# A change to a kernel

A Trainium2 kernel in raw Bass. Each change is traced through the code before it is run; then its result is given, and at the end why.

## The inputs

From the reference program:

~~~python
kernel_name = 'mk_conv_preact_d2_conv_nchw96_d9cb63'
~~~

The reference program's inputs, by name, type and shape:

~~~text
x: float32 [4, 96, 48, 48]
L0_conv_w1: float32 [192, 96]
L0_conv_b1: float32 [192]
L0_conv_w2: float32 [96, 192]
L0_conv_b2: float32 [96]
L0_conv_ln_w: float32 [96]
L0_conv_ln_b: float32 [96]
L1_conv_in_proj_w: float32 [384, 96]
L1_conv_conv_w: float32 [192, 1, 3, 3]
L1_conv_conv_b: float32 [192]
L1_conv_x_proj_w: float32 [4, 38, 192]
L1_conv_dt_proj_w: float32 [4, 192, 6]
L1_conv_dt_proj_b: float32 [4, 192]
L1_conv_A_log: float32 [4, 192, 16]
L1_conv_Ds: float32 [4, 192]
L1_conv_ln_g: float32 [192]
L1_conv_ln_b: float32 [192]
L1_conv_c1_w: float32 [384, 192, 1, 1]
L1_conv_c1_b: float32 [384]
L1_conv_bn1_g: float32 [384]
L1_conv_bn1_b: float32 [384]
L1_conv_bn1_m: float32 [384]
L1_conv_bn1_v: float32 [384]
L1_conv_c2_w: float32 [384, 1, 3, 3]
L1_conv_c2_b: float32 [384]
L1_conv_bn2_g: float32 [384]
L1_conv_bn2_b: float32 [384]
L1_conv_bn2_m: float32 [384]
L1_conv_bn2_v: float32 [384]
L1_conv_c3_w: float32 [96, 384, 1, 1]
L1_conv_c3_b: float32 [96]
L1_conv_se1_w: float32 [48, 96]
L1_conv_se1_b: float32 [48]
L1_conv_se2_w: float32 [96, 48]
L1_conv_se2_b: float32 [96]
~~~

## The kernel

This version passes the check below. Parts that the changes do not touch are left out, as marked.

~~~python
from contextlib import ExitStack
import concourse.bass as bass
from concourse import mybir
BATCH, C, H, W = 4, 96, 48, 48
L = H * W
E = 192
NSTATE = 16
RANK = 6
TOPK = 8
HALF_WIN = 6
ROWS = 8
CH = ROWS * W
NCH = L // CH
TQ_Y, TQ_X = 8, 16
KEY_Y, KEY_X = TQ_Y + 2 * HALF_WIN, TQ_X + 2 * HALF_WIN
KEYS = KEY_Y * KEY_X
KC = 4 * KEY_X
NKC = KEYS // KC
NT_Y, NT_X = H // TQ_Y, W // TQ_X
TILES = NT_Y * NT_X
PADW = W + 2
PADN = PADW * PADW
QS = 6
PC = L // 3
PC_CUTS = [(0, 512), (512, PC - 512)]
RUNS = 3 * QS
PIECES = RUNS * NSTATE
RING = 8
BLOCK = 4
Y_BANK, B_BANK, C_BANK = 0, 2, (4, 6)
DT_AT = 4
LN_1E12 = 27.631021115928547
CUB_SCALE = 3 ** -0.5
LOG_MARGIN = 6e-8
NEG = -1e30
XR = 2 * RANK
def key_origin(i, j):
    return (min(max(TQ_Y * i - HALF_WIN, 0), H - KEY_Y), min(max(TQ_X * j - HALF_WIN, 0), W - KEY_X))
def kind(i, n):
    return 0 if i == 0 else (2 if i == n - 1 else 1)
PACK = [("ident", 128), ("gmean", C), ("mean96", C), ("sum96", C), ("mean192", 128),
# ... lines 42 to 47 left out
BACK = [("c1a", 2 * E), ("c1bm", 2 * E), ("c3", 3 * C), ("se1", E // 4), ("se2", E // 2)]
def columns(table):
    at, out = 0, {}
    for name, width in table:
        out[name] = (at, width)
        at += width
    return out, at
PCOL, PWIDTH = columns(PACK)
BCOL, BWIDTH = columns(BACK)
XPM = 96 + XR
XPW = 3 * 4 * XPM
class Signal:
    def __init__(self, ctx, nc, name, per=1):
        self.sem = ctx.enter_context(nc.semaphore(name))
        self.per = per
    def at(self, b, k=None):
        return b * self.per + (self.per if k is None else k)
def build(nc, x, pack, back, xpw, masks, maskq, sels, out):
    f32, bf16 = mybir.dt.float32, mybir.dt.bfloat16
    ALU, ACT, AX = mybir.AluOpType, mybir.ActivationFunctionType, mybir.AxisListType
    with ExitStack() as ctx:
        def sb(name, shape, dt=f32):
            return ctx.enter_context(nc.sbuf_tensor(name, shape, dt))
        def sig(name, per=1):
            return Signal(ctx, nc, name, per)
        PK = sb("packed_weights", [128, PWIDTH])
        SEL = sb("state_selectors", [96, 3 * NSTATE * 128], bf16)
        MQ = sb("window_query_rows", [24, 128], bf16)
        X1 = sb("x_after_layer0", [C, L])
        XS = [sb(f"scan_input_{g}", [128, L]) for g in range(3)]
        PBC = sb("b_c_split_rows", [96, 4, L], bf16)
        RD = sb("dt_rows", [32 + XR, L])
        U = sb("work", [128, 5 * L + 2 * RING * PC + L])
        TW = sb("softplus_w", [128, L])
        TL = sb("softplus_l", [128, L])
        SM = sb("small", [128, 128])
        CARRY = sb("scan_state", [128, NSTATE])
        NA = sb("neg_a", [128, QS * NSTATE])
        PS = ctx.enter_context(nc.psum_tensor("psum", [128, 8, 512], f32))
        def w(name, rows=128, lo=0, n=None):
            at, width = PCOL[name]
            return PK[0:rows, at + lo:at + lo + (width - lo if n is None else n)]
        def wb(name, rows=128, lo=0, n=None):
            at, width = BCOL[name]
            return TW[0:rows, at + lo:at + lo + (width - lo if n is None else n)]
        def u(at, width=L, rows=128):
            return U[0:rows, at:at + width]
        def two_banks(bank):
            return PS[:, bank:bank + 2, :].rearrange("p a n -> p (a n)")[:, 0:PC]
        def piece_at(r):
            q, i = divmod(r, 3)
            return (2 - i if q % 2 else i) * PC
        def chunked(ap):
            return ap.rearrange("p (a b) -> p a b", b=CH)
        def image(ap):
            return ap.rearrange("p (h w) -> p h w", w=W)
        def image_t(ap):
            return ap.rearrange("p (w h) -> p h w", h=H)
        def ps6(rows, lo=0):
            return PS[lo:lo + rows, 0:NCH, 0:CH]
        def ps_rows(rows, lo=0):
            return ps6(rows, lo).rearrange("p a (r w) -> p a r w", w=W)
        def interior(pad):
            v = pad.rearrange("p (h w) -> p h w", w=PADW)[:, 1:1 + H, 1:1 + W]
            return v.rearrange("p (a r) w -> p a r w", r=ROWS)
        def one(name, rows=C, at=0):
            return w(name, rows, at, 1)
        def small(k, rows=C, n=1):
            return SM[0:rows, k:k + n]
        BN_STATS = 0
        MV, VC, DM, MG, STD, RSTD = 36, 38, 39, 40, 42, 44
# ... lines 119 to 121 left out
        CT = 104
        EPS5, ONE, CUBB, CUBC, LEAST = 120, 121, 122, 123, 124
        XG, XN, XL, SQ, NR, DD = (k * L for k in range(6))
        HID = [3 * L, 4 * L]
        at = 6 * L
# ... lines 127 to 131 left out
        assert at <= 11 * L
        def tb(name, t, rows=128):
            a, width = tile_at[name]
            return u(a + (t % 2) * width, width, rows)
        MK = PBC[0:24, 0:3, :].rearrange("p a n -> p (a n)")[:, 0:9 * KEYS]
        X0 = XS[0][0:C, :]
        FG = 0
        PAD = [L, L + PADN]
        FDIAG = L + 2 * PADN
        ACC = FDIAG + 9 * 128
        R1 = ACC + L
        T2 = R1 + L
        XP = T2 + L // 2
        assert XP + XPW <= 11 * L
        mid = u(T2, L // 2, 96).bitcast(bf16)
        G = [k * PC for k in range(RING)]
        A = [(RING + k) * PC for k in range(RING)]
        top = 2 * RING * PC
        DL = [top, top + L]
        CS = [top + 2 * L, top + 3 * L]
        UX = top + 4 * L
        YS = top + 5 * L
        YA, YB, SA, SBQ, SD = (k * L for k in range(5))
        PAD2 = [5 * L + k * PADN for k in range(3)]
        ZG = PAD2[2] + PADN
        BDIAG = ZG + L
        assert BDIAG + 9 * 128 <= 6 * L + 2 * RING * PC
        MIX = [4 * L, 3 * L, 2 * L]
        T3, OUT = 0, L
# ... lines 161 to 178 left out
                                        "agg_psum", "enhanced"))
        hid_psum, hid_ready, ffn_psum, x1_part, x1_ready = (sig(n, p) for n, p in (
            ("hidden_psum", 2), ("hidden", 2), ("ffn_psum", 1), ("x1_partial", 1), ("x1", 1)))
        pad_zero, fdiag, xi_psum, xi_pad, conv_psum, xs_ready = (sig(n, p) for n, p in (
            ("pads_zero", 1), ("conv_diag", 1), ("xi_psum", 2), ("xi_padded", 2), ("conv_psum", 1),
            ("scan_inputs", 4)))
        xp_psum, hi_ready, r1_ready, mid_ready, mid_moved, lo_ready, rd_ready = (sig(n, p) for n, p in (
            ("x_proj_psum", 4), ("split_hi", 4), ("split_rest", 4), ("split_mid", 4), ("split_mid_moved", 4),
            ("split_lo", 4), ("dt_rows_ready", 2)))
        dt_psum, dt_sb, sp_abs, sp_exp, sp_square, sp_ln, sp_quad, sp_cubic, sp_log1p, dlt_ready, cs_ready, \
            ux_ready = (sig(n, p) for n, p in (
                ("dt_psum", QS * 3), ("dt_raw", QS * 3), ("softplus_abs", QS), ("softplus_exp", QS),
                ("softplus_square", QS), ("softplus_ln", QS), ("softplus_quadratic", QS), ("softplus_cubic", QS),
                ("softplus_log1p", QS), ("dlt", QS), ("dlt_cumsum", QS), ("dlt_x", QS)))
        a_ready, g_ready, gu_ready, b_full, b_used, scanned, carried, c_full, ch_ready, y_added = (
# ... lines 194 to 210 left out
        LOADS = 3 * 16
        CONSTS = 2
        def alone(eng, *waits):
            for signal, count in waits:
                eng.wait_ge(signal.sem, count)
            eng.sem_inc(settled[eng.engine].sem, 1)
        block = ctx.enter_context(nc.Block())
        @block.sync
        def _(sp):
# ... lines 220 to 222 left out
            with sp.Fori(0, BATCH) as b:
                alone(sp, (batch_free, batch_free.at(b)))
                sp.dma_start(X0, x[bass.ds(b * C, C), :]).then_inc(x_in.sem, 16)
                sp.dma_start(MK, masks).then_inc(mask_in.sem, 16)
                sp.wait_ge(x1_ready.sem, x1_ready.at(b))
                sp.dma_start(u(XP, XPW), xpw).then_inc(xpw_in.sem, 16)
                sp.wait_ge(y_out.sem, y_out.at(b))
                sp.dma_start(TW[:, 0:BWIDTH], back).then_inc(back_in.sem, 16)
                alone(sp, (out_ready, out_ready.at(b)))
                sp.dma_start(out[bass.ds(b * C, C), :], u(OUT, L, C)).then_inc(stored.sem, 16)
# ... lines 233 to 236 left out
        def _(pool):
# ... lines 238 to 241 left out
            with pool.Fori(0, BATCH) as b:
                xn_img, xg_img = image(u(XN, L, C)), image(u(XG, L, C))
                def copies(t):
                    i, j = divmod(t, NT_X)
                    ky, kx = key_origin(i, j)
                    alone(pool, *([(kt_psum, kt_psum.at(b, t - 1))] if t >= 2 else []))
                    nc.gpsimd.tensor_copy(tb("query", t, C).rearrange("p (h w) -> p h w", w=TQ_X),
                                          xn_img[:, TQ_Y * i:TQ_Y * (i + 1), TQ_X * j:TQ_X * (j + 1)])\
                        .then_inc(q_ready.sem, 1)
                    nc.gpsimd.tensor_copy(tb("keys", t, C).rearrange("p (h w) -> p h w", w=KEY_X),
                                          xg_img[:, ky:ky + KEY_Y, kx:kx + KEY_X]).then_inc(k_ready.sem, 1)
                pool.wait_ge(xn_ready.sem, xn_ready.at(b))
                copies(0)
                for t in range(TILES):
                    if t + 1 < TILES:
                        copies(t + 1)
                    pool.wait_ge(exp2_ready.sem, exp2_ready.at(b, t + 1))
                    nc.gpsimd.tensor_tensor(tb("wts", t), tb("exp", t), tb("wts", t), ALU.subtract)\
                        .then_inc(wts_ready.sem, 1)
                alone(pool, (x1_ready, x1_ready.at(b)))
                nc.gpsimd.memset(u(PAD[0], 2 * PADN), 0.0).then_inc(pad_zero.sem, 1)
                for k in range(4):
                    alone(pool, (mid_ready, mid_ready.at(b, k + 1)))
                    nc.gpsimd.tensor_copy(PBC[32:64, k, :], mid[32:64, :]).then_inc(mid_moved.sem, 1)
                def cubic(q):
                    pool.wait_ge(sp_quad.sem, sp_quad.at(b, q + 1))
                    nc.gpsimd.tensor_tensor(TW[:, :], TW[:, :], u(CS[q % 2]), ALU.mult).then_inc(sp_cubic.sem, 1)
                def save_state(r, n):
                    q, i = divmod(r, 3)
                    t = b * PIECES + r * NSTATE + n
                    k = n % RING
                    alone(pool, (scanned, t + 1))
                    last = G[k] + (0 if q % 2 else PC - 1)
                    nc.gpsimd.tensor_copy(CARRY[:, n:n + 1], U[:, last:last + 1]).then_inc(carried.sem, 1)
                cubic(0)
                pending = []
                for r in range(RUNS):
                    q, i = divmod(r, 3)
                    if i == 0:
                        pool.wait_ge(dlt_ready.sem, dlt_ready.at(b, q + 1))
                        if q >= 1:
                            pool.wait_ge(gu_ready.sem, gu_ready.at(b, r * NSTATE))
                        nc.gpsimd.tensor_tensor(u(UX), u(DL[q % 2]), XS[q // 2][:, :], ALU.mult)\
                            .then_inc(ux_ready.sem, 1)
                        pool.wait_ge(ux_ready.sem, ux_ready.at(b, q + 1))
                    if i == 1 and q + 1 < QS:
                        cubic(q + 1)
                    at = piece_at(r)
                    for n in range(NSTATE):
                        t = b * PIECES + r * NSTATE + n
                        pool.wait_ge(g_ready.sem, t + 1)
                        gk = u(G[n % RING], PC)
                        nc.gpsimd.tensor_tensor(gk, gk, u(UX + at, PC), ALU.mult).then_inc(gu_ready.sem, 1)
                        pending.append((r, n))
                        if len(pending) > 3:
# ... lines 297 to 299 left out
                alone(pool, (ys_psum, ys_psum.at(b, 1)))
                nc.gpsimd.memset(u(PAD2[0], 3 * PADN), 0.0).then_inc(pad2_zero.sem, 1)
        @block.scalar
        def _(act):
            f = nc.scalar.activation
            act.wait_ge(loaded.sem, LOADS)
            act.wait_ge(setup_v.sem, 1)
            f(small(CT, 128, 3), w("bn1v"), ACT.Sqrt, bias=small(EPS5, 128)).then_inc(setup_a.sem, 1)
            f(small(CT + 3, 128, 3), w("bn2v"), ACT.Sqrt, bias=small(EPS5, 128)).then_inc(setup_a.sem, 1)
            f(NA[:, :], w("alog"), ACT.Copy, scale=-1.0).then_inc(setup_a.sem, 1)
            act.wait_ge(ready.sem, CONSTS)
            act.wait_ge(setup_a.sem, 3)
            with act.Fori(0, BATCH) as b:
                def group_norm(l):
                    act.wait_ge(gn_var.sem, gn_var.at(b, l + 1))
                    f(small(STD), PS[0:C, 7, 1:2], ACT.Sqrt, bias=small(EPS5)).then_inc(gn_std.sem, 1)
                def inverse_root(dst, src, bias, ln, done):
                    f(chunked(dst), src, ACT.Ln, bias=bias).then_inc(ln.sem, 1)
                    act.wait_ge(ln.sem, ln.at(b))
                    f(dst, dst, ACT.Exp, scale=-0.5).then_inc(done.sem, 1)
                group_norm(0)
                act.wait_ge(xg_ready.sem, xg_ready.at(b, 1))
                f(u(SQ, L, C), u(XG, L, C), ACT.Square).then_inc(sq_ready.sem, 1)
                act.wait_ge(ssq_ready.sem, ssq_ready.at(b))
                inverse_root(u(NR, L, C), ps6(C), small(LEAST), nrm_ln, nrm_inv)
                act.wait_ge(dev_ready.sem, dev_ready.at(b))
                f(u(SQ, L, C), u(DD, L, C), ACT.Square).then_inc(dsq_ready.sem, 1)
                act.wait_ge(lvar_ready.sem, lvar_ready.at(b))
                act.wait_ge(xn_ready.sem, xn_ready.at(b))
                inverse_root(u(NR, L, C), ps6(C), small(EPS5), lvar_ln, linv)
                for t in range(TILES):
                    p = t % 2
                    m8, nm = small(T_M8 + 8 * p, 128, 8), small(T_NM + p, 128)
                    act.wait_ge(m8_ready.sem, m8_ready.at(b, t + 1))
                    f(nm, m8[:, 0:1], ACT.Copy, scale=-1.0).then_inc(nm_ready.sem, 1)
                    act.wait_ge(nm_ready.sem, nm_ready.at(b, t + 1))
                    if t >= 2:
# ... lines 337 to 342 left out
                    f(tb("exp", t).rearrange("p (a n) -> p a n", a=2), PS[:, 2 * p:2 * p + 2, 0:KEYS // 2],
                      ACT.Exp, bias=nm).then_inc(exp_ready.sem, 1)
                    if t >= 2:
                        act.wait_ge(wt_psum.sem, wt_psum.at(b, t - 1))
                    f(tb("wts", t), tb("rest", t), ACT.Exp, bias=nm).then_inc(exp2_ready.sem, 1)
                    act.wait_ge(kt_psum.sem, kt_psum.at(b, t + 1))
                    if t >= 2:
                        act.wait_ge(agg_psum.sem, agg_psum.at(b, t - 1))
                    f(tb("keysT", t, KC), PS[0:KC, 6, 0:NKC * C], ACT.Copy).then_inc(kt_sb.sem, 1)
                for k in range(2):
                    act.wait_ge(hid_psum.sem, hid_psum.at(b, k + 1))
                    f(chunked(u(HID[k], L, C)), ps6(C), ACT.Relu, bias=one("b1", C, k)).then_inc(hid_ready.sem, 1)
                group_norm(1)
                act.wait_ge(pad_zero.sem, pad_zero.at(b))
                for k in range(2):
                    act.wait_ge(xi_psum.sem, xi_psum.at(b, k + 1))
                    f(interior(u(PAD[k], PADN)), ps_rows(128), ACT.Copy).then_inc(xi_pad.sem, 1)
                act.wait_ge(fconv.sem, fconv.at(b))
                f(XS[2][0:64, :], u(ACC, L, 64), ACT.Silu, bias=one("convb", 64, 1)).then_inc(xs_ready.sem, 1)
                f(image_t(XS[2][64:128, :]), image(U[64:128, ACC:ACC + L]), ACT.Silu,
                  bias=PK[64:128, PCOL["convb"][0] + 1:PCOL["convb"][0] + 2]).then_inc(xs_ready.sem, 1)
                act.wait_ge(conv_psum.sem, conv_psum.at(b))
                f(chunked(XS[0][:, :]), ps6(128), ACT.Silu, bias=one("convb", 128, 0)).then_inc(xs_ready.sem, 1)
                f(XS[1][:, :].rearrange("p (w a r) -> p a r w", a=NCH, r=ROWS), ps_rows(128), ACT.Silu,
                  bias=one("convb", 128, 0)).then_inc(xs_ready.sem, 1)
                for k in range(4):
                    act.wait_ge(xp_psum.sem, xp_psum.at(b, k + 1))
                    f(chunked(PBC[:, k, :]), ps6(96), ACT.Copy).then_inc(hi_ready.sem, 1)
                    if k % 2 == 0:
                        s = k // 2
                        f(chunked(RD[32 * s:32 * s + XR, :]), ps6(XR, 96), ACT.Copy).then_inc(rd_ready.sem, 1)
                    act.wait_ge(r1_ready.sem, r1_ready.at(b, k + 1))
                    if k >= 1:
                        act.wait_ge(mid_moved.sem, mid_moved.at(b, k))
                        act.wait_ge(lo_ready.sem, lo_ready.at(b, k))
                    f(mid, u(R1, L, 96), ACT.Copy).then_inc(mid_ready.sem, 1)
                def softplus(q):
                    p = q % 2
                    for j in range(3):
                        act.wait_ge(dt_psum.sem, dt_psum.at(b, q * 3 + j + 1))
                        f(u(DL[p] + j * PC, PC), two_banks(C_BANK[j % 2]), ACT.Identity,
                          bias=one("dtb", 128, q)).then_inc(dt_sb.sem, 1)
                    act.wait_ge(dt_sb.sem, dt_sb.at(b, (q + 1) * 3))
                    if q >= 2:
                        act.wait_ge(cs_ready.sem, cs_ready.at(b, q - 1))
                    f(u(CS[p]), u(DL[p]), ACT.Abs).then_inc(sp_abs.sem, 1)
                    act.wait_ge(sp_abs.sem, sp_abs.at(b, q + 1))
                    f(u(CS[p]), u(CS[p]), ACT.Exp, scale=-1.0).then_inc(sp_exp.sem, 1)
                    act.wait_ge(sp_exp.sem, sp_exp.at(b, q + 1))
                    if q >= 1:
                        act.wait_ge(dlt_ready.sem, dlt_ready.at(b, q))
                    f(TW[:, :], u(CS[p]), ACT.Square, bias=small(CUBB, 128), scale=CUB_SCALE)\
                        .then_inc(sp_square.sem, 1)
                    f(TL[:, :], u(CS[p]), ACT.Ln, bias=small(ONE, 128)).then_inc(sp_ln.sem, 1)
                    act.wait_ge(sp_square.sem, sp_square.at(b, q + 1))
                    f(TW[:, :], TW[:, :], ACT.Identity, bias=small(CUBC, 128)).then_inc(sp_quad.sem, 1)
                act.wait_ge(lo_ready.sem, lo_ready.at(b))
                softplus(0)
                for r in range(RUNS):
                    q, i = divmod(r, 3)
                    at = piece_at(r)
                    if i == 0:
                        act.wait_ge(dlt_ready.sem, dlt_ready.at(b, q + 1))
                        act.wait_ge(cs_ready.sem, cs_ready.at(b, q + 1))
                    def decay(n):
                        t = b * PIECES + r * NSTATE + n
                        act.wait_ge(y_added.sem, t + 1)
                        f(u(A[n % RING], PC), u(DL[q % 2] + at, PC), ACT.Exp,
                          scale=NA[:, q * NSTATE + n:q * NSTATE + n + 1]).then_inc(a_ready.sem, 1)
                    def guard(n):
                        t = b * PIECES + r * NSTATE + n
                        act.wait_ge(carried.sem, t + 1)
                        if r * NSTATE + n >= RING:
                            act.wait_ge(ch_ready.sem, ch_ready.at(b, r * NSTATE + n + 1 - RING))
                        f(u(G[n % RING], PC), u(CS[q % 2] + at, PC), ACT.Sigmoid,
                          scale=NA[:, q * NSTATE + n:q * NSTATE + n + 1], bias=small(LNC, 128))\
                            .then_inc(g_ready.sem, 1)
# ... lines 420 to 428 left out
                act.wait_ge(ys_psum.sem, ys_psum.at(b, 1))
                f(chunked(u(YA)), ps6(128), ACT.Identity, bias=small(DSUM, 128)).then_inc(ys_sb.sem, 1)
                act.wait_ge(ys_psum.sem, ys_psum.at(b, 2))
                f(chunked(u(YB, L, 64)), ps6(64), ACT.Identity, bias=small(DSUM + 1, 64)).then_inc(ys_sb.sem, 1)
                act.wait_ge(yd_ready.sem, yd_ready.at(b, 1))
                f(u(SA), u(YA), ACT.Square).then_inc(ysq_ready.sem, 1)
                act.wait_ge(yd_ready.sem, yd_ready.at(b, 2))
                f(u(SBQ, L, 64), u(YB, L, 64), ACT.Square).then_inc(ysq_ready.sem, 1)
                act.wait_ge(yvar_psum.sem, yvar_psum.at(b))
                inverse_root(u(SD), ps6(128), small(EPS5, 128), yvar_ln, yinv)
                act.wait_ge(pad2_zero.sem, pad2_zero.at(b))
                for k in range(3):
                    act.wait_ge(c1_psum.sem, c1_psum.at(b, k + 1))
                    f(interior(u(PAD2[k], PADN)), ps_rows(128), ACT.Relu, bias=small(B1C + k, 128),
                      scale=small(S1 + k, 128)).then_inc(c1_pad.sem, 1)
                for k in range(3):
                    if k < 2:
# ... lines 446 to 461 left out
        def _(pe):
# ... lines 463 to 466 left out
            def plane(lhs_rhs, rows, done, lo=0):
                for c in range(NCH):
                    for k, (lhs, rhs) in enumerate(lhs_rhs):
                        last = mm(PS[lo:lo + rows, c, 0:CH], lhs, rhs(c), start=(k == 0),
                                  stop=(k == len(lhs_rhs) - 1))
                last.then_inc(done.sem, 1)
            def cut(ap):
                return lambda c: ap[:, c * CH:(c + 1) * CH]
            def turned(ap):
                v = ap.rearrange("p (w h) -> p h w", h=H)
                return lambda c: v[:, c * ROWS:(c + 1) * ROWS, :]
            def taps(pad, diag):
                v = pad.rearrange("p (h w) -> p h w", w=PADW)
                return [(diag[:, k * 128:(k + 1) * 128],
                         lambda c, k=k: v[:, c * ROWS + k // 3:c * ROWS + k // 3 + ROWS, k % 3:k % 3 + W])
                        for k in range(9)]
            with pe.Fori(0, BATCH) as b:
                def group_norm(l):
                    pe.wait_ge(gn_mv.sem, gn_mv.at(b, l + 1))
                    mm(PS[0:C, 7, 0:1], w("gmean", C), small(MV), start=True, stop=True).then_inc(gn_mean.sem, 1)
                    pe.wait_ge(gn_vc.sem, gn_vc.at(b, l + 1))
                    mm(PS[0:C, 7, 1:2], w("gmean", C), small(VC), start=True, stop=True).then_inc(gn_var.sem, 1)
# ... lines 489 to 498 left out
                for t in range(TILES + 1):
# ... lines 500 to 514 left out
                    if t >= 1:
# ... lines 516 to 520 left out
                        for k in range(NKC):
                            last = mm(PS[0:KC, 4 + k // 4, (k % 4) * 128:(k % 4) * 128 + 128],
                                      tb("wts", r)[:, k * KC:(k + 1) * KC], tb("diag", r), start=True, stop=True)
                        last.then_inc(wt_psum.sem, 1)
                    if t < TILES:
                        if t >= 1:
                            pe.wait_ge(kt_sb.sem, kt_sb.at(b, t))
                        for k in range(NKC):
                            last = nc.tensor.transpose(PS[0:KC, 6, k * C:(k + 1) * C],
                                                       tb("keys", t, C)[:, k * KC:(k + 1) * KC],
                                                       w("ident", C, 0, C))
                        last.then_inc(kt_psum.sem, 1)
                    if t >= 1:
                        pe.wait_ge(wt_sb.sem, wt_sb.at(b, r + 1))
# ... lines 535 to 537 left out
                        for k in range(NKC):
                            last = mm(PS[0:C, 7, 0:128], tb("keysT", r, KC)[:, k * C:(k + 1) * C],
                                      tb("wtsT", r, KC)[:, k * 128:(k + 1) * 128], start=(k == 0),
                                      stop=(k == NKC - 1))
                        last.then_inc(agg_psum.sem, 1)
                pe.wait_ge(enh_ready.sem, enh_ready.at(b))
                for k in range(2):
# ... lines 545 to 553 left out
                plane([(w("in_b", C), cut(u(FG, L, C)))], 128, xi_psum)
                pe.wait_ge(xi_pad.sem, xi_pad.at(b, 2))
                pe.wait_ge(fdiag.sem, fdiag.at(b))
                plane(taps(u(PAD[0], PADN), u(FDIAG, 9 * 128)), 128, conv_psum)
                pe.wait_ge(xs_ready.sem, xs_ready.at(b, 4))
                pe.wait_ge(xpw_in.sem, b * 16 + 16)
                for k in range(4):
                    m = XPM if k % 2 == 0 else 96
                    if k >= 1:
                        pe.wait_ge(r1_ready.sem, r1_ready.at(b, k))
                        pe.wait_ge(rd_ready.sem, rd_ready.at(b, (k + 1) // 2))
                    plane([(u(XP + (g * 4 + k) * XPM, m), cut(XS[g][:, :])) for g in range(3)], m, xp_psum)
                def dt_product(q, j):
                    g, s = divmod(q, 2)
                    for c0, cw in PC_CUTS:
                        last = mm(PS[:, C_BANK[j % 2] + c0 // 512, 0:cw],
                                  PK[32 * s:32 * s + XR, PCOL["dtw"][0] + g * 128:PCOL["dtw"][0] + (g + 1) * 128],
                                  RD[32 * s:32 * s + XR, j * PC + c0:j * PC + c0 + cw], start=True, stop=True)
                    last.then_inc(dt_psum.sem, 1)
                def broadcast(r, n, which, bank, done):
                    g, s = divmod(r // 3, 2)
                    at = piece_at(r)
                    for c0, cw in PC_CUTS:
                        last = mm(PS[:, bank + c0 // 512, 0:cw],
                                  SEL[:, (g * NSTATE + n) * 128:(g * NSTATE + n + 1) * 128],
                                  PBC[:, 2 * s + which, at + c0:at + c0 + cw], start=True, stop=True)
                    last.then_inc(done.sem, 1)
                pe.wait_ge(rd_ready.sem, rd_ready.at(b))
                pe.wait_ge(lo_ready.sem, lo_ready.at(b))
                pe.wait_ge(mid_moved.sem, mid_moved.at(b))
                for j in range(3):
                    if j == 2:
                        pe.wait_ge(dt_sb.sem, dt_sb.at(b, 1))
                    dt_product(0, j)
                broadcast(0, 0, 0, B_BANK, b_full)
                pe.wait_ge(dt_sb.sem, dt_sb.at(b, 3))
                broadcast(0, 0, 1, C_BANK[0], c_full)
                for r in range(RUNS):
                    q, i = divmod(r, 3)
                    for n in range(NSTATE):
                        t = r * NSTATE + n
                        if t + 1 < PIECES:
# ... lines 596 to 601 left out
                            if i == 0 and q + 1 < QS and 0 <= j < 3:
                                pe.wait_ge(dt_sb.sem, dt_sb.at(b, (q + 1) * 3 + j + 1))
                            broadcast(r1, n1, 1, C_BANK[(t + 1) % 2], c_full)
                        pe.wait_ge(ch_ready.sem, ch_ready.at(b, t + 1))
                        if n == 0 and r >= 1:
                            pe.wait_ge(y_out.sem, y_out.at(b, r))
                        for c0, cw in PC_CUTS:
                            last = mm(PS[:, Y_BANK + c0 // 512, 0:cw], ident,
                                      u(A[n % RING] + c0, cw), start=(n == 0), stop=(n == NSTATE - 1),
                                      skip_group_check=True)
                        last.then_inc(y_added.sem, 1)
                        if i == 0 and q + 1 < QS and DT_AT <= n < DT_AT + 3:
                            dt_product(q + 1, n - DT_AT)
                pe.wait_ge(y_out.sem, y_out.at(b))
                plane([(ident, cut(XS[0][:, :])), (ident, turned(XS[1][:, :]))], 128, ys_psum)
                pe.wait_ge(ys_sb.sem, ys_sb.at(b, 1))
                plane([(ident[:, 0:64], cut(XS[2][:, :])), (ident[:, 64:128], turned(XS[2][:, :]))], 64, ys_psum)
                pe.wait_ge(ys_sb.sem, ys_sb.at(b, 2))
                plane([(w("mean192"), cut(u(YA))), (w("mean192", 64), cut(u(YB, L, 64)))], 128, ymu_psum)
# ... lines 621 to 647 left out
        def _(dve):
# ... lines 649 to 677 left out
            with dve.Fori(0, BATCH) as b:
# ... lines 679 to 705 left out
                dve.wait_ge(linv.sem, linv.at(b))
                v.tensor_tensor(u(XL, L, C), u(DD, L, C), u(NR, L, C), ALU.mult).then_inc(lnorm.sem, 1)
                dve.wait_ge(lnorm.sem, lnorm.at(b))
                v.tensor_scalar(u(XL, L, C), u(XL, L, C), one("ln0w"), one("ln0b"), ALU.mult, ALU.add)\
# ... lines 710 to 712 left out
                for t in range(TILES + 1):
# ... lines 714 to 738 left out
                    if t >= 1:
                        dve.wait_ge(agg_psum.sem, agg_psum.at(b, r + 1))
                        dst = xl_img[:, TQ_Y * i:TQ_Y * (i + 1), TQ_X * j:TQ_X * (j + 1)]
                        v.tensor_tensor(dst, dst, PS[0:C, 7, 0:128].rearrange("p (h w) -> p h w", w=TQ_X),
                                        ALU.add).then_inc(enh_ready.sem, 1)
                dve.wait_ge(enh_ready.sem, enh_ready.at(b))
                dve.wait_ge(ffn_psum.sem, ffn_psum.at(b))
                v.scalar_tensor_tensor(out=chunked(X1[:, :]), in0=ps6(C), scalar=one("b2"), in1=chunked(u(XL, L, C)),
                                       op0=ALU.add, op1=ALU.add).then_inc(x1_part.sem, 1)
                dve.wait_ge(x1_part.sem, x1_part.at(b))
                v.tensor_tensor(X1[:, :], X1[:, :], X0, ALU.add).then_inc(x1_ready.sem, 1)
                dve.wait_ge(x1_ready.sem, x1_ready.at(b))
                def diagonals(at, weights, done):
                    v.tensor_tensor(u(at, 9 * 128).rearrange("p (k m) -> p k m", k=9),
                                    w("ident").unsqueeze(1).broadcast_to([128, 9, 128]),
                                    weights.unsqueeze(2).broadcast_to([128, 9, 128]), ALU.mult)\
                        .then_inc(done.sem, 1)
                def depthwise(acc, pad, weights, lo, tap, done):
                    pv = pad.rearrange("p (h w) -> p h w", w=PADW)
                    for k in range(9):
                        src, wk = pv[:, k // 3:k // 3 + H, k % 3:k % 3 + W], weights[:, k:k + 1]
                        if k == 0:
                            v.tensor_scalar(image(acc), src, wk, None, ALU.mult).then_inc(tap.sem, 1)
                        else:
                            dve.wait_ge(tap.sem, tap.at(b, lo + k))
                            v.scalar_tensor_tensor(out=image(acc), in0=src, scalar=wk, in1=image(acc),
                                                   op0=ALU.mult, op1=ALU.add)\
                                .then_inc(tap.sem if k < 8 else done.sem, 1)
                group_norm(1, X1[:, :], u(FG, L, C))
                diagonals(FDIAG, w("convw", 128, 0, 9), fdiag)
                dve.wait_ge(xi_pad.sem, xi_pad.at(b, 2))
                depthwise(u(ACC), u(PAD[1], PADN), w("convw", 128, 9, 9), 0, ftap, fconv)
                for k in range(4):
                    dve.wait_ge(hi_ready.sem, hi_ready.at(b, k + 1))
                    if k >= 1:
                        dve.wait_ge(mid_ready.sem, mid_ready.at(b, k))
                        dve.wait_ge(lo_ready.sem, lo_ready.at(b, k))
                    v.tensor_tensor(chunked(u(R1, L, 96)), ps6(96), chunked(PBC[:, k, :]), ALU.subtract)\
                        .then_inc(r1_ready.sem, 1)
                    dve.wait_ge(mid_ready.sem, mid_ready.at(b, k + 1))
                    dve.wait_ge(r1_ready.sem, r1_ready.at(b, k + 1))
                    v.tensor_tensor(PBC[64:96, k, :], U[64:96, R1:R1 + L], mid[64:96, :], ALU.subtract)\
                        .then_inc(lo_ready.sem, 1)
                def log1p(q):
                    dve.wait_ge(sp_cubic.sem, sp_cubic.at(b, q + 1))
                    dve.wait_ge(sp_ln.sem, sp_ln.at(b, q + 1))
                    v.scalar_tensor_tensor(out=TL[:, :], in0=TL[:, :], scalar=LOG_MARGIN, in1=TW[:, :],
                                           op0=ALU.add, op1=ALU.min).then_inc(sp_log1p.sem, 1)
                def dlt_and_cumsum(q):
                    p = q % 2
                    dve.wait_ge(sp_log1p.sem, sp_log1p.at(b, q + 1))
                    v.scalar_tensor_tensor(out=u(DL[p]), in0=u(DL[p]), scalar=0.0, in1=TL[:, :],
                                           op0=ALU.max, op1=ALU.add).then_inc(dlt_ready.sem, 1)
                    dve.wait_ge(dlt_ready.sem, dlt_ready.at(b, q + 1))
                    d, o = u(DL[p]), u(CS[p])
                    if q % 2:
                        d, o = d[:, ::-1], o[:, ::-1]
                    v.tensor_tensor_scan(o, d, d, 0.0, ALU.add, ALU.max).then_inc(cs_ready.sem, 1)
                def y_run(r):
                    at = piece_at(r)
                    dve.wait_ge(y_added.sem, b * PIECES + (r + 1) * NSTATE + RING)
                    if r // 3 % 2 == 0:
                        v.tensor_copy(u(YS + at, PC), two_banks(Y_BANK)).then_inc(y_out.sem, 1)
                    else:
                        dve.wait_ge(y_out.sem, y_out.at(b, 3 * (r // 3)))
                        v.tensor_tensor(XS[r // 6][:, at:at + PC], u(YS + at, PC), two_banks(Y_BANK), ALU.add)\
                            .then_inc(y_out.sem, 1)
                log1p(0)
                dlt_and_cumsum(0)
                for r in range(RUNS):
                    q, i = divmod(r, 3)
                    for n in range(NSTATE):
# ... lines 811 to 813 left out
                        dve.wait_ge(b_full.sem, b_full.at(b, t + 1))
                        v.tensor_tensor(gk, gk, two_banks(B_BANK), ALU.mult).then_inc(b_used.sem, 1)
                        dve.wait_ge(b_used.sem, b_used.at(b, t + 1))
                        dve.wait_ge(a_ready.sem, a_ready.at(b, t + 1))
# ... lines 818 to 859 left out
def kernel(**inputs):
# ... lines 861 to 869 left out
    def put(table, arr, name, value, lo=0, row=0):
        value = value.reshape(value.shape[0], -1)
        at, width = table[name]
        assert lo + value.shape[1] <= width
        arr[row:row + value.shape[0], at + lo:at + lo + value.shape[1]] = value
    def P(name, value, lo=0, row=0):
        put(PCOL, pk, name, value, lo, row)
# ... lines 877 to 901 left out
    cw = l1["conv_w"].reshape(E, 9)
# ... lines 903 to 974 left out
    args = [nc.dram_tensor(f"in_{n}", v.shape, mybir.dt.from_np(v.dtype), kind="ExternalInput").ap()
            for n, v in arrays.items()]
    out = nc.dram_tensor("out", (BATCH * C, L), mybir.dt.float32, kind="ExternalOutput").ap()
# ... lines 978 to 981 left out
~~~

## The check

Each version is built for the chip and then run in the instruction-level simulator with its race detector on. The run must end, and the outputs must be finite and agree with the reference within bounds. A version can fail by a data race, a semaphore race, a deadlock, NaN or inf, wrong values, a read of memory that it has not written, or a refusal by the build. The simulator fills memory that was never written with NaN and refuses most reads of bytes that still belong to an earlier tile.

## Change 1, to the kernel above

~~~diff
--- before.py
+++ after.py
@@ -28,6 +28,7 @@
 RING = 8
 BLOCK = 4
 Y_BANK, B_BANK, C_BANK = 0, 2, (4, 6)
+DT_BANK = 6
 DT_AT = 4
 LN_1E12 = 27.631021115928547
 CUB_SCALE = 3 ** -0.5
@@ -101,6 +102,10 @@
             return ap.rearrange("p (a b) -> p a b", b=CH)
         def image(ap):
             return ap.rearrange("p (h w) -> p h w", w=W)
+        def half(h):
+            return slice(h * L // 2, (h + 1) * L // 2)
+        def ps3(rows, h, lo=0):
+            return PS[lo:lo + rows, 3 * h:3 * h + 3, 0:CH]
         def image_t(ap):
             return ap.rearrange("p (w h) -> p h w", h=H)
         def ps6(rows, lo=0):
@@ -139,10 +144,8 @@
         PAD = [L, L + PADN]
         FDIAG = L + 2 * PADN
         ACC = FDIAG + 9 * 128
-        R1 = ACC + L
-        T2 = R1 + L
-        XP = T2 + L // 2
-        assert XP + XPW <= 11 * L
+        R1 = 0
+        T2 = ACC + L
         mid = u(T2, L // 2, 96).bitcast(bf16)
         G = [k * PC for k in range(RING)]
         A = [(RING + k) * PC for k in range(RING)]
@@ -151,6 +154,8 @@
         CS = [top + 2 * L, top + 3 * L]
         UX = top + 4 * L
         YS = top + 5 * L
+        XP = YS
+        assert T2 + L // 2 <= top
         YA, YB, SA, SBQ, SD = (k * L for k in range(5))
         PAD2 = [5 * L + k * PADN for k in range(3)]
         ZG = PAD2[2] + PADN
@@ -182,9 +187,9 @@
         pad_zero, fdiag, xi_psum, xi_pad, conv_psum, xs_ready = (sig(n, p) for n, p in (
             ("pads_zero", 1), ("conv_diag", 1), ("xi_psum", 2), ("xi_padded", 2), ("conv_psum", 1),
             ("scan_inputs", 4)))
-        xp_psum, hi_ready, r1_ready, mid_ready, mid_moved, lo_ready, rd_ready = (sig(n, p) for n, p in (
-            ("x_proj_psum", 4), ("split_hi", 4), ("split_rest", 4), ("split_mid", 4), ("split_mid_moved", 4),
-            ("split_lo", 4), ("dt_rows_ready", 2)))
+        xp_psum, hi_ready, r1_ready, mid_ready, mid_placed, lo_ready, rd_ready = (sig(n, p) for n, p in (
+            ("x_proj_psum", 8), ("split_hi", 8), ("split_rest", 8), ("split_mid", 8), ("split_mid_placed", 8),
+            ("split_lo", 8), ("dt_rows_ready", 4)))
         dt_psum, dt_sb, sp_abs, sp_exp, sp_square, sp_ln, sp_quad, sp_cubic, sp_log1p, dlt_ready, cs_ready, \
             ux_ready = (sig(n, p) for n, p in (
                 ("dt_psum", QS * 3), ("dt_raw", QS * 3), ("softplus_abs", QS), ("softplus_exp", QS),
@@ -260,9 +265,6 @@
                         .then_inc(wts_ready.sem, 1)
                 alone(pool, (x1_ready, x1_ready.at(b)))
                 nc.gpsimd.memset(u(PAD[0], 2 * PADN), 0.0).then_inc(pad_zero.sem, 1)
-                for k in range(4):
-                    alone(pool, (mid_ready, mid_ready.at(b, k + 1)))
-                    nc.gpsimd.tensor_copy(PBC[32:64, k, :], mid[32:64, :]).then_inc(mid_moved.sem, 1)
                 def cubic(q):
                     pool.wait_ge(sp_quad.sem, sp_quad.at(b, q + 1))
                     nc.gpsimd.tensor_tensor(TW[:, :], TW[:, :], u(CS[q % 2]), ALU.mult).then_inc(sp_cubic.sem, 1)
@@ -365,39 +367,60 @@
                 f(chunked(XS[0][:, :]), ps6(128), ACT.Silu, bias=one("convb", 128, 0)).then_inc(xs_ready.sem, 1)
                 f(XS[1][:, :].rearrange("p (w a r) -> p a r w", a=NCH, r=ROWS), ps_rows(128), ACT.Silu,
                   bias=one("convb", 128, 0)).then_inc(xs_ready.sem, 1)
-                for k in range(4):
-                    act.wait_ge(xp_psum.sem, xp_psum.at(b, k + 1))
-                    f(chunked(PBC[:, k, :]), ps6(96), ACT.Copy).then_inc(hi_ready.sem, 1)
-                    if k % 2 == 0:
-                        s = k // 2
-                        f(chunked(RD[32 * s:32 * s + XR, :]), ps6(XR, 96), ACT.Copy).then_inc(rd_ready.sem, 1)
-                    act.wait_ge(r1_ready.sem, r1_ready.at(b, k + 1))
-                    if k >= 1:
-                        act.wait_ge(mid_moved.sem, mid_moved.at(b, k))
-                        act.wait_ge(lo_ready.sem, lo_ready.at(b, k))
-                    f(mid, u(R1, L, 96), ACT.Copy).then_inc(mid_ready.sem, 1)
-                def softplus(q):
+                def raw_dt(q, j, bank):
+                    act.wait_ge(dt_psum.sem, dt_psum.at(b, q * 3 + j + 1))
+                    f(u(DL[q % 2] + j * PC, PC), two_banks(bank), ACT.Identity,
+                      bias=one("dtb", 128, q)).then_inc(dt_sb.sem, 1)
+                def softplus_exp(q):
                     p = q % 2
-                    for j in range(3):
-                        act.wait_ge(dt_psum.sem, dt_psum.at(b, q * 3 + j + 1))
-                        f(u(DL[p] + j * PC, PC), two_banks(C_BANK[j % 2]), ACT.Identity,
-                          bias=one("dtb", 128, q)).then_inc(dt_sb.sem, 1)
                     act.wait_ge(dt_sb.sem, dt_sb.at(b, (q + 1) * 3))
                     if q >= 2:
                         act.wait_ge(cs_ready.sem, cs_ready.at(b, q - 1))
                     f(u(CS[p]), u(DL[p]), ACT.Abs).then_inc(sp_abs.sem, 1)
                     act.wait_ge(sp_abs.sem, sp_abs.at(b, q + 1))
                     f(u(CS[p]), u(CS[p]), ACT.Exp, scale=-1.0).then_inc(sp_exp.sem, 1)
+                def softplus_square(q):
                     act.wait_ge(sp_exp.sem, sp_exp.at(b, q + 1))
                     if q >= 1:
                         act.wait_ge(dlt_ready.sem, dlt_ready.at(b, q))
-                    f(TW[:, :], u(CS[p]), ACT.Square, bias=small(CUBB, 128), scale=CUB_SCALE)\
+                    f(TW[:, :], u(CS[q % 2]), ACT.Square, bias=small(CUBB, 128), scale=CUB_SCALE)\
                         .then_inc(sp_square.sem, 1)
-                    f(TL[:, :], u(CS[p]), ACT.Ln, bias=small(ONE, 128)).then_inc(sp_ln.sem, 1)
                     act.wait_ge(sp_square.sem, sp_square.at(b, q + 1))
                     f(TW[:, :], TW[:, :], ACT.Identity, bias=small(CUBC, 128)).then_inc(sp_quad.sem, 1)
+                def softplus_ln(q):
+                    f(TL[:, :], u(CS[q % 2]), ACT.Ln, bias=small(ONE, 128)).then_inc(sp_ln.sem, 1)
+                def softplus(q):
+                    for j in range(3):
+                        raw_dt(q, j, C_BANK[j % 2])
+                    softplus_exp(q)
+                    softplus_square(q)
+                    softplus_ln(q)
+                for j in range(9):
+                    if j < 8:
+                        k, h = divmod(j, 2)
+                        act.wait_ge(xp_psum.sem, xp_psum.at(b, j + 1))
+                        f(chunked(PBC[:, k, half(h)]), ps3(96, h), ACT.Copy).then_inc(hi_ready.sem, 1)
+                        if k % 2 == 0:
+                            f(chunked(RD[16 * k:16 * k + XR, half(h)]), ps3(XR, h, 96), ACT.Copy)\
+                                .then_inc(rd_ready.sem, 1)
+                    if j >= 1:
+                        k, h = divmod(j - 1, 2)
+                        act.wait_ge(r1_ready.sem, r1_ready.at(b, j))
+                        if j >= 3:
+                            act.wait_ge(lo_ready.sem, lo_ready.at(b, j - 2))
+                        f(mid[64:96, half(h)], U[64:96, R1 + h * L // 2:R1 + (h + 1) * L // 2], ACT.Copy)\
+                            .then_inc(mid_ready.sem, 1)
+                        f(PBC[32:64, k, half(h)], U[32:64, R1 + h * L // 2:R1 + (h + 1) * L // 2], ACT.Copy)\
+                            .then_inc(mid_placed.sem, 1)
+                    if 2 <= j < 5:
+                        raw_dt(0, j - 2, DT_BANK)
+                    if j == 4:
+                        softplus_exp(0)
+                    if j == 5:
+                        softplus_square(0)
+                    if j == 6:
+                        softplus_ln(0)
                 act.wait_ge(lo_ready.sem, lo_ready.at(b))
-                softplus(0)
                 for r in range(RUNS):
                     q, i = divmod(r, 3)
                     at = piece_at(r)
@@ -557,19 +580,31 @@
                 plane(taps(u(PAD[0], PADN), u(FDIAG, 9 * 128)), 128, conv_psum)
                 pe.wait_ge(xs_ready.sem, xs_ready.at(b, 4))
                 pe.wait_ge(xpw_in.sem, b * 16 + 16)
-                for k in range(4):
-                    m = XPM if k % 2 == 0 else 96
-                    if k >= 1:
-                        pe.wait_ge(r1_ready.sem, r1_ready.at(b, k))
-                        pe.wait_ge(rd_ready.sem, rd_ready.at(b, (k + 1) // 2))
-                    plane([(u(XP + (g * 4 + k) * XPM, m), cut(XS[g][:, :])) for g in range(3)], m, xp_psum)
-                def dt_product(q, j):
+                def dt_product(q, j, bank):
                     g, s = divmod(q, 2)
                     for c0, cw in PC_CUTS:
-                        last = mm(PS[:, C_BANK[j % 2] + c0 // 512, 0:cw],
+                        last = mm(PS[:, bank + c0 // 512, 0:cw],
                                   PK[32 * s:32 * s + XR, PCOL["dtw"][0] + g * 128:PCOL["dtw"][0] + (g + 1) * 128],
                                   RD[32 * s:32 * s + XR, j * PC + c0:j * PC + c0 + cw], start=True, stop=True)
                     last.then_inc(dt_psum.sem, 1)
+                for j in range(8):
+                    k, h = divmod(j, 2)
+                    m = XPM if k % 2 == 0 else 96
+                    if j >= 2:
+                        pe.wait_ge(r1_ready.sem, r1_ready.at(b, j - 1))
+                        if k % 2 == 1:
+                            pe.wait_ge(rd_ready.sem, rd_ready.at(b, j - 1 if k == 1 else j - 3))
+                    for c in range(3 * h, 3 * h + 3):
+                        for g in range(3):
+                            last = mm(PS[0:m, c, 0:CH], u(XP + (g * 4 + k) * XPM, m),
+                                      XS[g][:, c * CH:(c + 1) * CH], start=(g == 0), stop=(g == 2))
+                    last.then_inc(xp_psum.sem, 1)
+                    if 2 <= j < 5:
+                        if j == 2:
+                            pe.wait_ge(rd_ready.sem, rd_ready.at(b, 2))
+                        else:
+                            pe.wait_ge(dt_sb.sem, dt_sb.at(b, j - 2))
+                        dt_product(0, j - 2, DT_BANK)
                 def broadcast(r, n, which, bank, done):
                     g, s = divmod(r // 3, 2)
                     at = piece_at(r)
@@ -578,15 +613,10 @@
                                   SEL[:, (g * NSTATE + n) * 128:(g * NSTATE + n + 1) * 128],
                                   PBC[:, 2 * s + which, at + c0:at + c0 + cw], start=True, stop=True)
                     last.then_inc(done.sem, 1)
-                pe.wait_ge(rd_ready.sem, rd_ready.at(b))
                 pe.wait_ge(lo_ready.sem, lo_ready.at(b))
-                pe.wait_ge(mid_moved.sem, mid_moved.at(b))
-                for j in range(3):
-                    if j == 2:
-                        pe.wait_ge(dt_sb.sem, dt_sb.at(b, 1))
-                    dt_product(0, j)
+                pe.wait_ge(mid_placed.sem, mid_placed.at(b))
+                pe.wait_ge(dt_sb.sem, dt_sb.at(b, 3))
                 broadcast(0, 0, 0, B_BANK, b_full)
-                pe.wait_ge(dt_sb.sem, dt_sb.at(b, 3))
                 broadcast(0, 0, 1, C_BANK[0], c_full)
                 for r in range(RUNS):
                     q, i = divmod(r, 3)
@@ -611,7 +641,7 @@
                                       skip_group_check=True)
                         last.then_inc(y_added.sem, 1)
                         if i == 0 and q + 1 < QS and DT_AT <= n < DT_AT + 3:
-                            dt_product(q + 1, n - DT_AT)
+                            dt_product(q + 1, n - DT_AT, C_BANK[(n - DT_AT) % 2])
                 pe.wait_ge(y_out.sem, y_out.at(b))
                 plane([(ident, cut(XS[0][:, :])), (ident, turned(XS[1][:, :]))], 128, ys_psum)
                 pe.wait_ge(ys_sb.sem, ys_sb.at(b, 1))
@@ -742,11 +772,11 @@
                         v.tensor_tensor(dst, dst, PS[0:C, 7, 0:128].rearrange("p (h w) -> p h w", w=TQ_X),
                                         ALU.add).then_inc(enh_ready.sem, 1)
                 dve.wait_ge(enh_ready.sem, enh_ready.at(b))
+                v.tensor_tensor(X1[:, :], u(XL, L, C), X0, ALU.add).then_inc(x1_part.sem, 1)
                 dve.wait_ge(ffn_psum.sem, ffn_psum.at(b))
-                v.scalar_tensor_tensor(out=chunked(X1[:, :]), in0=ps6(C), scalar=one("b2"), in1=chunked(u(XL, L, C)),
-                                       op0=ALU.add, op1=ALU.add).then_inc(x1_part.sem, 1)
                 dve.wait_ge(x1_part.sem, x1_part.at(b))
-                v.tensor_tensor(X1[:, :], X1[:, :], X0, ALU.add).then_inc(x1_ready.sem, 1)
+                v.scalar_tensor_tensor(out=chunked(X1[:, :]), in0=ps6(C), scalar=one("b2"), in1=chunked(X1[:, :]),
+                                       op0=ALU.add, op1=ALU.add).then_inc(x1_ready.sem, 1)
                 dve.wait_ge(x1_ready.sem, x1_ready.at(b))
                 def diagonals(at, weights, done):
                     v.tensor_tensor(u(at, 9 * 128).rearrange("p (k m) -> p k m", k=9),
@@ -768,17 +798,21 @@
                 diagonals(FDIAG, w("convw", 128, 0, 9), fdiag)
                 dve.wait_ge(xi_pad.sem, xi_pad.at(b, 2))
                 depthwise(u(ACC), u(PAD[1], PADN), w("convw", 128, 9, 9), 0, ftap, fconv)
-                for k in range(4):
-                    dve.wait_ge(hi_ready.sem, hi_ready.at(b, k + 1))
-                    if k >= 1:
-                        dve.wait_ge(mid_ready.sem, mid_ready.at(b, k))
-                        dve.wait_ge(lo_ready.sem, lo_ready.at(b, k))
-                    v.tensor_tensor(chunked(u(R1, L, 96)), ps6(96), chunked(PBC[:, k, :]), ALU.subtract)\
-                        .then_inc(r1_ready.sem, 1)
-                    dve.wait_ge(mid_ready.sem, mid_ready.at(b, k + 1))
-                    dve.wait_ge(r1_ready.sem, r1_ready.at(b, k + 1))
-                    v.tensor_tensor(PBC[64:96, k, :], U[64:96, R1:R1 + L], mid[64:96, :], ALU.subtract)\
-                        .then_inc(lo_ready.sem, 1)
+                for j in range(9):
+                    if j < 8:
+                        k, h = divmod(j, 2)
+                        dve.wait_ge(hi_ready.sem, hi_ready.at(b, j + 1))
+                        if j >= 2:
+                            dve.wait_ge(mid_placed.sem, mid_placed.at(b, j - 1))
+                            dve.wait_ge(lo_ready.sem, lo_ready.at(b, j - 1))
+                        v.tensor_tensor(chunked(u(R1 + h * L // 2, L // 2, 96)), ps3(96, h),
+                                        chunked(PBC[:, k, half(h)]), ALU.subtract).then_inc(r1_ready.sem, 1)
+                    if j >= 1:
+                        k, h = divmod(j - 1, 2)
+                        dve.wait_ge(mid_ready.sem, mid_ready.at(b, j))
+                        dve.wait_ge(r1_ready.sem, r1_ready.at(b, j))
+                        v.tensor_tensor(PBC[64:96, k, half(h)], U[64:96, R1 + h * L // 2:R1 + (h + 1) * L // 2],
+                                        mid[64:96, half(h)], ALU.subtract).then_inc(lo_ready.sem, 1)
                 def log1p(q):
                     dve.wait_ge(sp_cubic.sem, sp_cubic.at(b, q + 1))
                     dve.wait_ge(sp_ln.sem, sp_ln.at(b, q + 1))
~~~

### Trace

1. The hunks, in order.
   - `DT_BANK = 6` is new: PSUM banks 6 and 7.
   - `half(h)` gives 1152-column halves. `ps3` gives banks 0-2 or 3-5.
   - `R1` moves to 0, `T2` to `ACC + L`, `XP` to `YS`.
   - The x_proj signals become 8 per batch, `rd_ready` 4, and `mid_moved` becomes `mid_placed`.
   - Pool loses its four copies.
   - ACT runs a 9-trip half-plane loop with the softplus of q=0 inside. `softplus` is split, with Ln now after the quadratic.
   - PE runs 8 half-products with three `dt_product(0, ..)` inside, and the waits before the first broadcast change.
   - `dt_product` gets a bank argument.
   - DVE forms X1 in the other order.
   - DVE's split loop goes to halves.

2. Space. PADN=2500, so FDIAG=2304+5000=7304, ACC=8456 and T2=10760. `mid` ends at 11912, and top=12288, so the assert holds. YS=12288+11520=23808. XPW=12·108=1296, which ends at 25104 inside U's 26112 columns. RD has 44 rows, and `16 * k` with k=2 gives 32..43. All fit.

3. Does XP in its new place hit live data? The load waits for `x1_ready`, behind `enh_ready.at(b)`, behind the last `agg_psum`, so the attention tiles are finished. UX ends at 23808 exactly. YS is first written by `y_run(0)`, which waits on `y_added`. PE issues those matmuls after its XP reads, and DVE has by then consumed all eight `xp_psum` through `hi_ready`. Free of overlap in time.

4. Is FG still needed when R1 covers 0..2303? PE reads FG for the two xi planes; ACT waits for `xi_psum`, and the first R1 write waits for `hi_ready` 1, behind `xp_psum` 1. PE lines after the scan are partly left out, but G[0..2] (0..2303) would overwrite FG before them in either version. PAD[0] begins at 2304, just past R1.

5. Early softplus buffers. `raw_dt(0, ..)` writes DL[0]=12288..14591, `mid` ends at 11912, and XP has moved away from 14216. CS[0]=16896..19199 is untouched by the split. TW held the previous batch's `back` weights; that batch ends before `batch_free`, `x_in` and this batch's chain. TL is next read by `log1p(0)`, which waits for `sp_ln`.

6. PE counts against PSUM reuse.
   - j=0 and 1 follow `xs_ready` 4.
   - j=2 rewrites banks 0-2, last read by ACT for j=0 (hi, rd) and DVE's r1 number 1. It waits r1≥1, and rd≥j-1=1.
   - j=3: r1≥2, rd≥2. j=4: r1≥3; its banks held k=1, which has no RD copy.
   - j=6: r1≥5, rd≥3, the RD copy of j=4. j=7: r1≥6, rd≥4.
   - ACT's hi read precedes r1, because DVE waits for `hi_ready`.
   - The RD copy reads partitions 96-107 while DVE reads 0-95 of the same banks. By the Trainium skill's PSUM page, different quadrants of one bank may be accessed together.

7. Banks 6-7. The earlier users are the attention tiles and group_norm's bank 7 (partly left out); the printed ACT reader `f(small(STD), PS[0:C, 7, 1:2]..)` comes before ACT's later xs work, which PE awaits. `dt_product(0,0)` waits rd≥2, both halves of RD rows 0-11, which columns 0..767 need. Products 1 and 2 wait `dt_sb` 1 and 2, so ACT has emptied the bank. Rows 32-43 for q=1 are covered by rd≥4 at j=7.

8. Do the interleaved waits form a cycle?
   - PE: xp1, xp2, (r1≥1) xp3, (rd≥2) dt1, (r1≥2) xp4, (dt_sb≥1) dt2, (r1≥3) xp5, (dt_sb≥2) dt3.
   - ACT j=1: hi2, rd2, (r1≥1) mid1, placed1. j=2: (xp3) hi3, (r1≥2) mid2, then dt1, dt_sb1. j=3: (xp4) hi4, (r1≥3, lo≥1) mid3, dt_sb2. j=4: (xp5) hi5, (r1≥4, lo≥2) mid4, then dt3.
   - DVE j=1: (hi2) r1#2, (mid1) lo1. j=2: (hi3, placed1, lo1) r1#3, (mid2) lo2. j=3: (hi4, placed2) r1#4.
   - Each wait names an earlier event. At j=8 ACT needs r1≥8 from DVE's j=7, and DVE then needs mid≥8. The loops drain.

9. Reuse of R1, `mid` and PBC.
   - DVE step j rewrites the half of item j-2 and waits `mid_placed` and `lo_ready` ≥ j-1. ACT's `mid_placed` increment follows its second R1 read, and its `mid` copy precedes it in strict FIFO, with DVE already having waited mid≥j-1.
   - ACT at j=3 overwrites `mid` half 0 and waits lo≥1, its last reader; j=8 waits lo≥6, right for item 7.
   - `PBC[32:64]` held the hi rows that DVE subtracts; ACT replaces them only after `r1_ready` j. DVE writes rows 64-95, disjoint.
   - Is `mid` unwritten anywhere it is read? Only rows 64-95 are read, and ACT writes those.
   - Starts at partitions 32 and 64 are legal, and both inputs of the lo subtraction start in quadrant 2.

10. End of the split. PE waits lo 8, placed 8 and dt_sb 3 before banks 2-5 and PBC are touched; lo 8 follows r1 8, so those banks are read out. ACT waits lo 8 before the ring starts. Its last R1 read (columns 1152..2303) is followed by its own `guard` writes to G[1] and G[2] with no wait on placed 8. That is a write after a read on one engine; the skill calls ACT strict FIFO, so the later write trails the earlier read. A detector that insisted on a completion wait there would object, a small remaining doubt.

11. Softplus for q≥1. Square waits `dlt_ready` q, and Ln follows it, so TL is free. Ln reads CS after the `sp_exp` wait. DVE's scan overwrites CS only after `sp_log1p`, which needs both cubic and ln. `dt_product(q + 1, ..)` gets `C_BANK[(n - DT_AT) % 2]`, the same banks ACT reads. Pool's `cubic(0)` waits `sp_quad`, so losing the copies strands no printed wait. Whether anything counts `settled` lies in left-out lines.

12. X1. `XL + X0` waits for the full `enh_ready`; the second op waits `ffn_psum` and `x1_part`, and reads one PSUM operand. PE reads XL at the same time, read against read. The sum is regrouped only in rounding.

13. No fault follows. The riskiest new access is R1 in 0..2303 under G[0..2], closed by `act.wait_ge(lo_ready.sem, lo_ready.at(b))` for DVE and by ACT's own order for its reads. The forecast is a pass.

Verdict before the run: it passes the check (chance of passing: 84 in 100).

### Result

The version failed with a data race.

~~~text
RaceCondition: Single-core race (core 0)
WRITE(work) without proper synchronization with prior op READ(work) which is Activation instruction #145, but this WRITE is only synchronized with Activation instructions through #144.
Prior Instruction I-2733 : ACT Activation out=[dt.bfloat16@b_c_split_rows_set+302976:[[9216, 32], [1, 1152]]] in=[dt.float32@work_set+836736:[[26112, 32], [1, 1152]], 0, 1, 0] func=ActivationFunctionType.Copy  update:S[split_mid_placed]++1
Current Instruction I-2746 : ACT Activation wait:S[state_saved]>=R[Activation_tmp_2743] out=[dt.float32@work_set+768:[[26112, 128], [1, 768]]] in=[dt.float32@work_set+16896:[[26112, 128], [1, 768]], dt.float32@small_set+102:[[128, 128], [1, 1]], dt.float32@neg_a_set+1:[[96, 128], [1, 1]], 0] func=ActivationFunctionType.Sigmoid  update:S[guard]++1
~~~

## Trying a fix

Step 10 named this. I-2733 is the last `mid_placed` copy, Activation #145, reading R1 columns 1152..2303; I-2746 is `guard(1)`, writing G[1], columns 768..1535. ACT's `lo_ready` wait reaches only #144, the `mid` copy, so ACT must also wait for `mid_placed` 8.

~~~diff
--- before.py
+++ after.py
@@ -422,4 +422,5 @@
                         softplus_ln(0)
                 act.wait_ge(lo_ready.sem, lo_ready.at(b))
+                act.wait_ge(mid_placed.sem, mid_placed.at(b))
                 for r in range(RUNS):
                     q, i = divmod(r, 3)
~~~

`mid_placed` rises once in each of ACT's eight items, so `mid_placed.at(b)` is its full count for the batch and is met by copies already issued: no deadlock. It completes every R1 read before G[1] and G[2] are written, while `lo_ready` still covers DVE's reads and the `mid` copies. No space or count changes. What remains is a fault in left-out lines that this race stopped the run from reaching. Chance of passing: 90 in 100.

The patched version passed the check.

The run confirms that ordering the ring behind `mid_placed` 8 removes the race and that no later fault shows; the patched version was not run on a chip. It cures the fault and keeps the whole change. What it gives up is slight: `guard(0)` writes columns 0..767, which the last copy never reads, so the wait could have stood just before `guard(1)`.

## Why change 1 failed

The message supplies the rule for these two ACT instructions: the write needs proper synchronization with the earlier read, even on one engine.

Before the change `R1` began at `ACC + L`, Pool read `mid` for rows 32-63, and ACT's last `R1` read was the `mid` copy itself, whose `mid_ready` increment `lo_ready` covered.

Chip harm was not tested. The Trainium skill's PSUM page calls ScalarE's queue strict FIFO; harm looks unlikely, yet unsettled.

The trace in hindsight. Step 10 reached the exact pair and noted "with no wait on placed 8". It then let the pair go on "the skill calls ACT strict FIFO, so the later write trails the earlier read". Queue order was taken as good enough for the checker, and step 13 repeated this with "ACT's own order for its reads".

The printed code argued otherwise. DVE reads `R1` in its own subtraction, then waits `lo_ready.at(b, j - 1)`, a signal only DVE raises, before rewriting that half: a same-engine wait for a write after a read. The ACT pair had no counterpart. The doubt was found and should have decided the forecast. Step 7 also overstates one need: columns 0..767 lie in `half(0)`, so the first `dt_product` needs only the first half of those rows. Its wait covers more than that, and the slip played no part in the failure.

To carry over. When a change moves a buffer under a region the same engine later writes, find that engine's last read of the old data and check that, before the write, a wait on that engine itself covers, directly or through another engine, that read's own increment or one from a later compute instruction of that engine, or that an explicit drain of that engine stands between. Under this race detector, between two Activation instructions neither queue order nor a wait reaching only the instruction before it is enough.
